# A change to a kernel

A Trainium2 kernel in raw Bass. Each change is traced through the code before it is run; then its result is given, and at the end why.

## The inputs

From the reference program:

~~~python
kernel_name = 'mk_xattn_ffn_d2_seqx_r8_659a2a'
~~~

The reference program's inputs, by name, type and shape:

~~~text
x: float32 [16, 56, 256]
ctx_2048: float32 [16, 1500, 256]
L0_xattn_Wq: float32 [256, 256]
L0_xattn_bq: float32 [256]
L0_xattn_Wkv: float32 [256, 512]
L0_xattn_bkv: float32 [512]
L0_xattn_Wp: float32 [256, 256]
L0_xattn_bp: float32 [256]
L0_ffn_gate_w: float32 [256, 32]
L0_ffn_wg: float32 [32, 256, 96]
L0_ffn_wu: float32 [32, 256, 96]
L0_ffn_wd: float32 [32, 96, 256]
L0_ffn_sg: float32 [256, 192]
L0_ffn_su: float32 [256, 192]
L0_ffn_sd: float32 [192, 256]
L1_xattn_decay: float32 []
L1_xattn_W_in: float32 [256, 256]
L1_xattn_b_in: float32 [256]
L1_xattn_W_out: float32 [256, 256]
L1_xattn_b_out: float32 [256]
L1_xattn_gamma: float32 [256]
L1_xattn_beta: float32 [256]
L1_ffn_router_w: float32 [8, 256]
L1_ffn_w1: float32 [8, 352, 256]
L1_ffn_w2: float32 [8, 256, 176]
~~~

## The kernel

This version passes the check below. Parts that the changes do not touch are left out, as marked.

~~~python
import math
from contextlib import ExitStack
import concourse.bass as bass
from concourse import mybir
BATCH, SEQ, DIM = 16, 56, 256
TOK = BATCH * SEQ
LCTX = 1500
NKEY = BATCH * LCTX
HEADS, HDIM = 16, 16
P = 128
NC = DIM // P
TT = 2 * SEQ
NTT = TOK // TT
HALF = TOK // 2
TPH = HALF // TT
KT = 125
# ... lines 17 to 19 left out
VGEN = 2 * GEN
CT = 24
# ... lines 22 to 24 left out
NQB = TOK // QB
# ... lines 26 to 42 left out
N_EXP0, N_SEL0, F0 = 32, 6, 96
N_ALL0 = N_EXP0 + 2
N_EXP1, N_SEL1, F1 = 8, 2, 176
HID0, HID1 = N_ALL0 * F0, N_EXP1 * F1
FT0, FT1 = -(-HID0 // P), -(-HID1 // P)
WGROUP = 6
BANK = 512
ROUND = 12582912.0
# ... lines 51 to 56 left out
def build(nc, t):
# ... lines 58 to 62 left out
    def semaphore(name):
        return stages[-1].enter_context(nc.semaphore(name))
# ... lines 65 to 72 left out
    def sbuf(st, name, shape, dt=f32):
        return st.enter_context(nc.sbuf_tensor(name, shape, dt))
    def psum(st, name, shape, dt=f32):
# ... lines 76 to 78 left out
    dve_wrote, pool_wrote, pe_wrote = semaphore("dve_wrote"), semaphore("pool_wrote"), semaphore("pe_wrote")
    def dve_done(ins):
        ins.then_inc(dve_wrote, 1)
        dve.wait_ge(dve_wrote, 1).then_inc(dve_wrote, -1)
    def pool_done(ins):
        ins.then_inc(pool_wrote, 1)
        pool.wait_ge(pool_wrote, 1).then_inc(pool_wrote, -1)
# ... lines 86 to 102 left out
    ident = sbuf(ctx, "ident", [P, P])
# ... lines 104 to 110 left out
    hT = sbuf(ctx, "hT", [P, NC, TOK])
# ... lines 112 to 137 left out
    def constants():
# ... lines 139 to 143 left out
        def dve_program():
            dve.wait_ge(ident_ready, 1).then_inc(ident_ready, -1)
            dve.tensor_copy(ident_b[:, :], ident[:, :]).then_inc(ident_b_ready, 1)
# ... lines 147 to 155 left out
    class LayerNorm:
        def __init__(self, st, x, h, tag):
            self.x, self.h = x, h
            self.stats = sbuf(st, "ln_stats" + tag, [TT, NTT, 6])
            self.mv = sbuf(st, "ln_mv" + tag, [TT, NTT, 2])
            self.std = sbuf(st, "ln_std" + tag, [TT, NTT])
            self.var_ready, self.std_ready = semaphore("var_ready" + tag), semaphore("std_ready" + tag)
# ... lines 163 to 172 left out
        def normal(self, tiles):
            std = self.std[:, tiles[0]:tiles[-1] + 1]
            dve.wait_ge(self.std_ready, 1).then_inc(self.std_ready, -1)
            dve_done(dve.reciprocal(std, std))
            for i in tiles:
                last = dve.tensor_scalar(self.h[:, i, :], self.x[:, i, :], self.mv[:, i, 0:1], self.std[:, i:i + 1],
                                         ALU.subtract, ALU.mult)
            return last
        def on_dve(self):
            self.sums(range(NTT))
            self.variance(range(NTT))
            return self.normal(range(NTT))
        def on_act(self, tiles=range(NTT)):
            std = self.std[:, tiles[0]:tiles[-1] + 1]
            act.wait_ge(self.var_ready, 1).then_inc(self.var_ready, -1)
            act.activation(std, std, ACT.Sqrt).then_inc(self.std_ready, 1)
# ... lines 189 to 226 left out
    def load_values(h, j):
        groups = CT // VGEN
# ... lines 229 to 255 left out
        part = vr[:, half * VTILES:(half + 1) * VTILES, :]
# ... lines 257 to 260 left out
        tiles = slice(half * VTILES, (half + 1) * VTILES)
# ... lines 262 to 265 left out
    def keys_and_values():
        st = ExitStack()
# ... lines 268 to 287 left out
        warm = sbuf(st, "warm", [1, 1])
# ... lines 289 to 297 left out
        GROUPS = NTT * HEADS
# ... lines 299 to 309 left out
        norm = LayerNorm(st, resid, h, "q")
# ... lines 311 to 321 left out
        wq_landed, h_ready, h_turned, hT_ready, q_ready, q_kept, sc_ready, sc_stored = (
# ... lines 323 to 373 left out
        class Count:
            def __init__(self):
                self.used = 0
# ... lines 377 to 413 left out
        def pe_program():
# ... lines 415 to 514 left out
            for n in range(NGEN):
                piece = pieces(n - 4)
                for p in range(2):
# ... lines 518 to 523 left out
                    if (n, p) == (0, 1):
                        pe.wait_ge(h_ready, 1).then_inc(h_ready, -1)
# ... lines 526 to 553 left out
        def dve_program():
# ... lines 555 to 558 left out
            def quantised(m):
# ... lines 560 to 562 left out
                made = dve.tensor_scalar(parts[n % 4][:, 2 * p:2 * p + 2, 0:DIM], scaled[m % 2][:, :, :], ROUND, ROUND,
                                         ALU.add, ALU.subtract)
                if p == 1:
                    made.then_inc(kr_ready, 1)
# ... lines 567 to 626 left out
            dve.scalar_tensor_tensor(bias[:, :], bias_part[2], ident[0:PARTS, 2:3], bias[:, :],
                                     ALU.mult, ALU.add).then_inc(bias_ready, 1)
# ... lines 629 to 631 left out
            norm.on_dve().then_inc(h_ready, 1)
# ... lines 633 to 638 left out
            for m in range(2 * NGEN):
# ... lines 640 to 660 left out
                dve.tensor_scalar(scale, amax[m % 2][:, :, :], 1.0 / QMAX, TINY, ALU.mult, ALU.max).then_inc(scale_step, 1)
# ... lines 662 to 670 left out
                dve.tensor_tensor(by_head(scaled[m % 2]), keys_of(m), per_head(inv, 2), ALU.mult).then_inc(x_done, 1)
# ... lines 672 to 698 left out
        def pool_program():
# ... lines 700 to 728 left out
            for n in range(NGEN):
                q4, r4 = by_head(kq[n % 2]), by_head(rest[n % 2])
                if n in (2, 3):
                    half = slice((n - 2) * GROUPS // 2, (n - 1) * GROUPS // 2)
                    if n == 2:
                        pool.wait_ge(ints_ready, 1).then_inc(ints_ready, -1)
                    made = pool.tensor_tensor(q_groups()[:, half, :], q_part(0)[:, half, :], per_group(q_sc)[:, half, :],
                                              ALU.mult)
                    if n == 3:
                        made.then_inc(qv_ready, 1)
                if n in (5, 6):
                    half = slice((n - 5) * GROUPS // 2, (n - 4) * GROUPS // 2)
                    if n == 5:
                        pool.wait_ge(qh_ready, 1).then_inc(qh_ready, -1)
                    made = pool.tensor_tensor(q_groups()[:, half, :], q_groups()[:, half, :], q_part(1)[:, half, :],
                                              ALU.subtract)
                    if n == 6:
                        made.then_inc(qr_ready, 1)
                if n in (8, 9):
                    half = slice((n - 8) * GROUPS // 2, (n - 7) * GROUPS // 2)
                    if n == 8:
                        pool.wait_ge(qm_ready, 1).then_inc(qm_ready, -1)
                    made = pool.tensor_tensor(q_part(3)[:, half, :], q_groups()[:, half, :], q_part(2)[:, half, :],
                                              ALU.subtract)
                    if n == 9:
                        made.then_inc(ql_ready, 1)
# ... lines 755 to 759 left out
                if n == 1:
                    pool.wait_ge(qi_ready, 1).then_inc(qi_ready, -1)
                    pool.tensor_tensor(q_groups(), q_groups(), per_group(q_amax), ALU.mult).then_inc(qs_ready, 1)
# ... lines 763 to 785 left out
        def act_program():
# ... lines 787 to 862 left out
            for n in range(NGEN + 4):
                if n == 3:
                    act.wait_ge(ints_ready, 1).then_inc(ints_ready, -1)
                    first = q_parts.rearrange("p (t x) -> p t x", t=NTT)[:, :, 0:HDIM]
# ... lines 867 to 897 left out
                if n == 0:
                    act.wait_ge(h_turned, 1).then_inc(h_turned, -1)
                    copy_transposed(hT, ps_q).then_inc(hT_ready, 1)
# ... lines 901 to 927 left out
    LAG = 5
    QUART = HALF // 2
    UNITS = NQB * NPIECE
    SCORES = NCH * UNITS
    EARLY = (1, 0, 1, 0, 1, 1, 0, 1, 1, 1, 1, 1)
# ... lines 933 to 937 left out
    def attention():
        st = ExitStack()
# ... lines 940 to 943 left out
        zeros = sbuf(st, "zeros", [KT, HALF], bf16)
# ... lines 945 to 950 left out
        one = sbuf(st, "one", [1, 1])
# ... lines 952 to 990 left out
        class Turn:
            def __init__(self):
                self.used, self.banks = 0, 4
# ... lines 994 to 996 left out
        def pieces(step, ahead, more):
            before = sum(EARLY) if ahead else 0
# ... lines 999 to 1097 left out
        def pe_program():
# ... lines 1099 to 1123 left out
            def piece(n, y):
                j, at, b = n // UNITS, n % UNITS // NQB, n % NQB
# ... lines 1126 to 1166 left out
            def clear_sums():
                for g in range(4):
                    pe.matmul(psav[g * QUAD:(g + 1) * QUAD, 0:HALF], zeros[:, 0:QUAD], zeros[:, :],
                              start=True, stop=True, tile_position=(0, g * QUAD))
# ... lines 1171 to 1228 left out
            def head(h1, h2, finished, y, more):
                first, second = h1 is not None, h2 is not None
                def step_sums(i, u, head_start):
                    at = i - LAG - (1 - i % 2)
# ... lines 1233 to 1293 left out
                if not first:
# ... lines 1295 to 1327 left out
        def act_program():
            def scores(i, u, v_used, both):
# ... lines 1330 to 1335 left out
                for g in range(2):
                    ready = pair_ready if both and g == 1 else s2_ready
                    act.wait_ge(ready, 1).then_inc(ready, -1)
                    act.activation(e[i % SLOTS][0:KT, g, :], score_bank(i, g, both)[0:KT, 0:HALF], ACT.Exp,
                                   scale=sk[u][:, i:i + 1]).then_inc(e_wrote, 1)
            def copy_sums():
                act.wait_ge(sums_done, 1).then_inc(sums_done, -1)
                act.wait_ge(av_stored, 128).then_inc(av_stored, -128)
                act.activation(av[:, :], psav[:, 0:HALF], ACT.Copy).then_inc(av_ready, 1)
            def head(h1, h2, finished, y, more):
                def chunk(j, u, head_start, last):
                    if h2 is None:
                        return
                    for i in range(CT):
                        scores(i, u, not head_start or finished is not None, h1 is None)
                        if head_start and finished is not None and i == LAG - 2:
# ... lines 1352 to 1357 left out
        def dve_program():
            turn = Turn()
            def piece(n, y):
                j, at, b = n // UNITS, n % UNITS // NQB, n % NQB
                ps = turn.next()
                dve.wait_ge(s1_ready, 1).then_inc(s1_ready, -1)
                top = dve.tensor_reduce(unit_max[:, b, j * NPIECE + at:j * NPIECE + at + 1], ps[:, 0:SB], axis=AX.X,
# ... lines 1365 to 1384 left out
            def value_sums(u, half):
                ps = turn.next()
                dve.wait_ge(vs_ready, 1).then_inc(vs_ready, -1)
                copied = dve.tensor_copy(zt[u][3 * QUAD:, half * CT // 2:(half + 1) * CT // 2, 0:HDIM],
                                         ps[3 * QUAD:, 0:VCOLS].rearrange("p (t d) -> p t d", d=HDIM))
                if half == 0:
# ... lines 1391 to 1395 left out
            def weights():
                dve_done(dve.memset(ones_c[:, :], 1.0))
                dve_done(dve.tensor_scalar(keep[:, :], ones_c[:, :], decay[:, 0:1], None, ALU.mult))
                dve_done(dve.tensor_tensor_scan(weight[:, :], keep[:, :], ones_c[:, :], 0.0, ALU.mult, ALU.add))
                dve_done(dve.tensor_reduce(wsum[:, :], weight[:, :], axis=AX.X, op=ALU.add))
                dve_done(dve.tensor_copy(keep[:, :], weight[:, ::-1]))
            def rounded(i):
                dve.wait_ge(e_odd, 1).then_inc(e_odd, -1)
                dve.tensor_scalar(r[i % SLOTS][:, :, :], e[i % SLOTS][0:KT, :, :], 1.0, HALFWORD, ALU.mult, ALU.add)\
                   .then_inc(r_odd, 1)
            def weigh_context(b, c):
# ... lines 1407 to 1409 left out
                dve_done(dve.tensor_tensor_reduce(out=prod[:, :], in0=cb[u][:, c, :], in1=keep[:, :], scale=1.0,
                                                  scalar=0.0, op0=ALU.mult, op1=ALU.add,
# ... lines 1412 to 1423 left out
            def scale_projection():
# ... lines 1425 to 1427 left out
                for c in range(NC):
                    last = dve.tensor_tensor(wp[:, c, :], wp[:, c, :], ps[:, c:c + 1].to_broadcast([P, DIM]), ALU.mult)
# ... lines 1430 to 1437 left out
            def normalise(c, g):
# ... lines 1439 to 1441 left out
                dve_done(dve.tensor_tensor(hT[0:rows, c, g * HALF:(g + 1) * HALF], raw[0:rows, g, :], ps[0:rows, 0:HALF],
                                           ALU.mult))
# ... lines 1444 to 1450 left out
            def kept_sums(j, i):
# ... lines 1452 to 1463 left out
                if (j, i) == (NCH - 1, CT - 8):
                    dve.wait_ge(bias_landed, 32).then_inc(bias_landed, -32)
                    dve.tensor_scalar(b_in[:, :], b_in[:, :], wsum[:, 0:1], None, ALU.mult).then_inc(b_in_ready, 1)
                if (j, i) == (NCH - 1, CT - 6):
                    add_bias()
            def last_head():
                dve.wait_ge(z_folded, 1).then_inc(z_folded, -1)
                dve_done(dve.reciprocal(attn_last[:, :], ps2[0][0:QUAD + HDIM, 0:HALF]))
                dve.wait_ge(av_folded, 1).then_inc(av_folded, -1)
                dve.tensor_tensor(attn_last[:, :], attn_last[:, :], ps2[1][0:QUAD + HDIM, 0:HALF], ALU.mult)\
                   .then_inc(last_ready, 1)
            def head(h1, h2, finished, y, more):
                first, second = h1 is not None, h2 is not None
                def chunk(j, u, head_start, last):
                    summed = value_steps(j, finished is not None, more) if (last if not second else first or not last) else ()
                    if not first and head_start:
                        turn.banks = 3
                        weights()
                    for i in range(CT):
                        step = j * CT + i
                        todo = pieces(step, finished is not None, more) if first else []
                        if not first and i % 2 == 1:
                            rounded(i)
                        if not first and i in WEIGHED:
                            weigh_context(j * 2 + WEIGHED.index(i) // NC, WEIGHED.index(i) % NC)
                        if not first:
                            kept_sums(j, i)
                        if first and step == MAIN:
                            head_max(h1)
                        if first and step == MAIN + 1:
                            high_part()
                        if first and step == MAIN + 3:
# ... lines 1496 to 1498 left out
                        if i in summed:
                            value_sums(1 - u, summed.index(i))
                        if first and head_start and finished is None and i == LAG - 1:
                            for half in range(2):
                                value_sums(u, half)
                        for ahead, n in todo[-1:]:
                            piece(n, 1 - y if ahead else y)
                        if first and step == MAIN + TURNED:
# ... lines 1507 to 1513 left out
            for g in range(2):
                lo = g * QUAD
                dve.tensor_tensor(fold[:, g, :], ident[:, lo:lo + HDIM], ident[:, lo + 2 * QUAD:lo + 2 * QUAD + HDIM], ALU.add)
                lo += HDIM
                last = dve.tensor_tensor(fold_z[:, g, :], ident[:, lo:lo + 1].to_broadcast([P, HDIM]),
                                         ident[:, lo + 2 * QUAD:lo + 2 * QUAD + 1].to_broadcast([P, HDIM]), ALU.add)
# ... lines 1520 to 1522 left out
            for m in range(NC):
                last = dve.tensor_scalar(mean[:, m, :], ps1[0][:, m * BATCH:(m + 1) * BATCH], b_in[:, m:m + 1], 1.0 / LCTX,
                                         ALU.add, ALU.mult)
# ... lines 1526 to 1529 left out
        def pool_program():
            def rounded(i):
                pool.wait_ge(e_ready, 1).then_inc(e_ready, -1)
                pool.tensor_scalar(r[i % SLOTS][:, :, :], e[i % SLOTS][0:KT, :, :], 1.0, HALFWORD, ALU.mult, ALU.add)\
                    .then_inc(r_ready, 1)
            def chunk(u, h, shared):
                for i in range(CT):
                    if not shared or i % 2 == 0:
                        rounded(i)
                    if h is not None and i in SCALED:
                        scaled_values(h, SCALED.index(i))
                    if h is not None and i in WHOLE:
                        if i == WHOLE[0]:
                            pool.wait_ge(v_free[1 - u], 1).then_inc(v_free[1 - u], -1)
                        whole_values(vt[1 - u], WHOLE.index(i))
            pool.sem_inc(v_free[1], 1)
            pool_done(pool.memset(zeros[:, :], 0.0))
            for u in range(2):
                pool_done(pool.memset(zt[u][:, :, :], 0.0))
                pool_done(pool.memset(zt[u][:, :, HDIM:], 1.0))
                pool_done(pool.affine_select(out=zt[u][:, :, HDIM:], in_=zt[u][:, :, HDIM:], compare_op=ALU.is_ge,
                                             fill=0.0, base=KT - 1, pattern=[[0, CT]], channel_multiplier=-1))
            pool.sem_inc(ones_ready, 1)
            pool_done(pool.memset(one[:, :], 1.0))
            pool_done(pool.memset(head_sel[:, :], 1.0))
            pool_done(pool.affine_select(out=head_sel[:, :], in_=head_sel[:, :], compare_op=ALU.is_ge, fill=0.0,
                                         base=0, pattern=[[1, DIM]], channel_multiplier=-HDIM))
            pool_done(pool.affine_select(out=head_sel[:, :], in_=head_sel[:, :], compare_op=ALU.is_ge, fill=0.0,
# ... lines 1558 to 1569 left out
    def half_tiles(g):
        return slice(g * TPH, (g + 1) * TPH)
    def turn_half(h, hT, ps, g):
        for c in range(NC):
            for i in range(TPH):
                last = pe.transpose(ps[:, 2 * g + c, i * TT:(i + 1) * TT], h[:, g * TPH + i, c * P:(c + 1) * P],
                                    ident[0:TT, 0:TT])
        return last
    def copy_half(hT, ps, g):
        for c in range(NC):
            last = act.activation(hT[:, c, g * HALF:(g + 1) * HALF], ps[:, 2 * g + c, 0:HALF], ACT.Copy)
        return last
    def project_half(hT, w, ps, g, width):
        to = routes(ps, g, width)
        for i in range(TPH):
            for c in range(NC):
                lo = g * HALF + i * TT
                last = pe.matmul(to[:, i, :], hT[:, c, lo:lo + TT], w[:, c, 0:width], start=(c == 0), stop=(c == NC - 1))
        return last
# ... lines 1589 to 1597 stand in the diff
            self.parts = sbuf(st, "comb_parts" + tag, [TT, NTT, n_exp, PARTS], bf16)
            self.combT = sbuf(st, "combT" + tag, [self.rows, TOK], bf16)
            (self.sel_ready, self.parts_ready, self.comb_turned, self.comb_ready, self.gate_full, self.w_full,
             self.up_full, self.gate_ready, self.w_read, self.hid_ready, self.dn_done) = (
                semaphore(n + tag) for n in ("sel_ready", "cparts_ready", "comb_turned", "comb_ready", "gate_full",
                                             "w_full", "up_full", "gate_ready", "w_read", "hid_ready", "dn_done"))
# ... lines 1604 to 1612 stand in the diff
                sp.dma_start(self.ffn.gu_w[:, lo:hi, :], w_gu[:, lo:hi, :]).then_inc(ld, 16)
                sp.dma_start(self.ffn.dn_w[:, lo:hi, :], w_dn[:, lo:hi, :]).then_inc(ld, 16)
        def on_pool(self):
            by_expert = self.sel[:, :].rearrange("p (e f) -> p e f", f=self.f)
            pool_done(pool.memset(by_expert, 1.0))
            pool_done(pool.affine_select(out=by_expert, in_=by_expert, compare_op=ALU.is_ge, fill=0.0, base=0,
                                         pattern=[[-PARTS, self.n], [0, self.f]], channel_multiplier=1))
# ... lines 1620 to 1627 left out
        def turn_weights(self, g):
            pe.wait_ge(self.parts_ready, 1).then_inc(self.parts_ready, -1)
            for i in range(TPH):
                last = pe.transpose(self.ffn.ps_turn[0:self.rows, i * TT:(i + 1) * TT],
                                    self.parts[:, g * TPH + i, :, :].rearrange("p e r -> p (e r)"), ident_b[0:TT, 0:TT])
            last.then_inc(self.comb_turned, 1)
        def copy_weights(self, g):
# ... lines 1635 to 1641 stand in the diff
                    at = c * 2 * P + lo
                    last = pe.matmul(ps[0:n, 0:HALF], ffn.gu_w[:, x, at:at + n], hT[:, c, g * HALF:(g + 1) * HALF],
                                     start=(c == 0), stop=(c == NC - 1))
                return last
            def spread(x, n, g):
# ... lines 1647 to 1653 stand in the diff
                if used is not None and g == 1 and x in (WGROUP - 1, 2 * WGROUP - 1):
                    pe_done(last)
                    pe.sem_inc(used, 1)
                    pe.sem_inc(self.dn_done, 1)
                else:
                    last.then_inc(self.dn_done, 1)
            def clear_sums(g):
                for i in range(g * TPH // 2, (g + 1) * TPH // 2):
# ... lines 1662 to 1711 stand in the diff
            x = resid[:, half_tiles(g), :]
            dve_done(dve.tensor_tensor(x, x, self.ffn.ps_down[:, half_tiles(g), :], ALU.add))
    class HiddenLayers:
        def __init__(self, st, psa, psb):
# ... lines 1716 to 1727 stand in the diff
        def on_dve(vals, mask, g):
            for i in range(g * TPH, (g + 1) * TPH):
                last = dve.max(top[:, i, :], vals[:, i, :])
            dve_done(last)
            for i in range(g * TPH, (g + 1) * TPH):
                last = dve.match_replace(out=marked[:, i, :], in_to_replace=top[:, i, :], in_values=vals[:, i, :],
                                         imm_value=-3.0e38)
            dve_done(last)
            tiles = half_tiles(g)
            dve_done(dve.tensor_tensor(mask[:, tiles, :], marked[:, tiles, pad:], vals[:, tiles, pad:], ALU.not_equal))
        return top, on_dve
    PAD0, PAD1 = 8 - N_SEL0, 8 - N_SEL1
    def over_tokens(v, width):
        return v[:, :].rearrange("p (o d) -> p o d", o=1).to_broadcast([TT, TPH, width])
    def per_token(v, width):
        return v.rearrange("p (t o) -> p t o", o=1).to_broadcast([TT, TPH, width])
    class FirstBlock:
        def __init__(self, st, h, hT, ps, psb, experts):
            self.h, self.hT, self.ps, self.experts = h, hT, ps, experts
            self.psp = psb[0:TT, :, :].rearrange("p b (i n) -> p (b i) n", n=DIM)
            self.gw = sbuf(st, "gate_w", [P, NC, N_EXP0])
            self.score = sbuf(st, "score", [TT, NTT, N_EXP0 + PAD0])
            self.mask = sbuf(st, "mask0", [TT, NTT, N_EXP0])
# ... lines 1751 to 1756 stand in the diff
        def on_pe(self, part, g):
            if part == 2:
                pe.wait_ge(self.h_ready, 1).then_inc(self.h_ready, -1)
                turn_half(self.h, self.hT, self.ps, g).then_inc(self.h_turned, 1)
            if part == 3:
                if g == 0:
                    pe.wait_ge(self.gw_landed, 16).then_inc(self.gw_landed, -16)
                pe.wait_ge(self.hT_ready, 1).then_inc(self.hT_ready, -1)
                project_half(self.hT, self.gw, self.ps, g, N_EXP0).then_inc(self.gated, 1)
# ... lines 1766 to 1782 stand in the diff
            tiles = range(g * TPH, (g + 1) * TPH)
            comb, score, mask = (x[:, half_tiles(g), :] for x in (self.experts.comb, self.score, self.mask))
            total = self.total[:, half_tiles(g)]
            if part == 0:
                self.norm.sums(tiles)
# ... lines 1788 to 1794 stand in the diff
                dve_done(dve.tensor_tensor(mask, mask, score[:, :, PAD0:], ALU.mult))
                dve_done(dve.tensor_reduce(total, mask, axis=AX.X, op=ALU.add))
            if part == 5:
                dve_done(dve.tensor_scalar(total, total, 1e-20, None, ALU.add))
                dve_done(dve.reciprocal(total, total))
                dve_done(dve.tensor_tensor(comb[:, :, 0:N_EXP0], mask, per_token(total, N_EXP0), ALU.mult))
                self.experts.split_weights(g)
# ... lines 1802 to 1804 left out
    class SecondBlock:
        def __init__(self, st, h, hT, ps, experts):
            self.h, self.hT, self.ps, self.experts = h, hT, ps, experts
            self.psp = ps[0:TT, :, :].rearrange("p b (i n) -> p (b i) n", n=DIM)
            self.sel = sbuf(st, "sel", [BATCH, TOK])
            self.z = sbuf(st, "z", [TT, NTT, DIM])
            self.gamma = sbuf(st, "gamma", [TT, DIM])
            self.beta = sbuf(st, "beta", [TT, DIM])
            self.rw = sbuf(st, "router_w", [P, NC, N_EXP1])
            self.logit = sbuf(st, "logit", [TT, NTT, N_EXP1 + PAD1])
            self.diff = sbuf(st, "diff", [TT, NTT, N_EXP1])
            self.mask = sbuf(st, "mask1", [TT, NTT, N_EXP1])
            self.total = sbuf(st, "total1", [TT, NTT])
            self.norm_z, self.norm_y, self.norm_1 = (
                LayerNorm(st, x, y, tag) for x, y, tag in ((resid, self.z, "z"), (self.z, h, "y"), (resid, h, "1")))
            self.top, self.choose = top_mask(st, "1", N_EXP1, PAD1)
            (self.rw_landed, self.gb_landed, self.sel_ready, self.resid_ready, self.summed, self.h_ready, self.h_turned,
             self.hT_ready, self.routed, self.diff_ready, self.exp_ready) = (
                semaphore(n) for n in ("rw_landed", "gb_landed", "sel_ready", "resid_ready", "summed", "h1_ready",
                                       "h1_turned", "hT1_ready", "routed", "diff_ready", "exp_ready"))
        def on_pe(self, part, g):
            if part == 1:
                if g == 0:
                    pe.wait_ge(self.sel_ready, 1).then_inc(self.sel_ready, -1)
                pe.wait_ge(self.resid_ready, 1).then_inc(self.resid_ready, -1)
                for i in range(g * TPH, (g + 1) * TPH):
                    last = pe.matmul(self.psp[:, i, :], self.sel[:, i * TT:(i + 1) * TT], summary[:, :], start=True,
                                     stop=True)
                last.then_inc(self.summed, 1)
            if part == 7:
                pe.wait_ge(self.h_ready, 1).then_inc(self.h_ready, -1)
                turn_half(self.h, self.hT, self.ps, g).then_inc(self.h_turned, 1)
            if part == 8:
                if g == 0:
                    pe.wait_ge(self.rw_landed, 16).then_inc(self.rw_landed, -16)
                pe.wait_ge(self.hT_ready, 1).then_inc(self.hT_ready, -1)
                project_half(self.hT, self.rw, self.ps, g, N_EXP1).then_inc(self.routed, 1)
# ... lines 1842 to 1854 stand in the diff
            if part == 9:
# ... lines 1856 to 1861 stand in the diff
            tiles, of = range(g * TPH, (g + 1) * TPH), half_tiles(g)
            x, z, h = resid[:, of, :], self.z[:, of, :], self.h[:, of, :]
            if part == 0:
                dve.sem_inc(self.resid_ready, 1)
                self.norm_z.sums(tiles)
            if part == 1:
                self.norm_z.variance(tiles)
            if part == 2:
                dve_done(self.norm_z.normal(tiles))
# ... lines 1871 to 1875 left out
            if part == 4:
                dve_done(self.norm_y.normal(tiles))
                if g == 0:
                    dve.wait_ge(self.gb_landed, 32).then_inc(self.gb_landed, -32)
                dve_done(dve.tensor_tensor(h, h, over_tokens(self.gamma, DIM), ALU.mult))
# ... lines 1881 to 1886 left out
            if part == 7:
                self.norm_1.normal(tiles).then_inc(self.h_ready, 1)
            logit, diff, mask = (y[:, of, :] for y in (self.logit, self.diff, self.mask))
            total = self.total[:, of]
            if part == 9:
                dve.wait_ge(self.routed, 1).then_inc(self.routed, -1)
                dve_done(dve.tensor_copy(logit[:, :, PAD1:], routes(self.ps, g, N_EXP1)))
                self.choose(self.logit, self.mask, g)
                dve.tensor_tensor(diff, logit[:, :, PAD1:], self.top[:, of, PAD1:PAD1 + 1]
                                  .to_broadcast([TT, TPH, N_EXP1]), ALU.subtract).then_inc(self.diff_ready, 1)
            if part == 10:
                dve.wait_ge(self.exp_ready, 1).then_inc(self.exp_ready, -1)
                dve_done(dve.tensor_tensor(diff, diff, mask, ALU.mult))
                dve_done(dve.tensor_reduce(total, diff, axis=AX.X, op=ALU.add))
                dve_done(dve.reciprocal(total, total))
                dve_done(dve.tensor_tensor(self.experts.comb[:, of, :], diff, per_token(total, N_EXP1), ALU.mult))
                self.experts.split_weights(g)
    def epilogue():
        st = ExitStack()
        h = sbuf(st, "h0", [TT, NTT, DIM])
        ps, psb = psum(st, "ps_a", [P, 4, BANK]), psA
# ... lines 1908 to 1919 stand in the diff
            sp.dma_start(two_.rw[:, :, :], halves_of(t["router_wT"])).then_inc(two_.rw_landed, 16)
            sp.dma_start(two_.gamma[:, :], bcast(t["L1_xattn_gamma"], TT)).then_inc(two_.gb_landed, 16)
            sp.dma_start(two_.beta[:, :], bcast(t["L1_xattn_beta"], TT)).then_inc(two_.gb_landed, 16)
            second.on_sp(t["gu1"], t["dn1"], tiles_used)
            for g in range(2):
                sp.wait_ge(out_ready, 1).then_inc(out_ready, -1)
# ... lines 1926 to 1931 stand in the diff
            pool_done(pool.affine_select(out=sel[:, :], in_=sel[:, :], compare_op=ALU.is_ge, fill=0.0,
                                         base=0, pattern=[[1, TOK]], channel_multiplier=-SEQ))
            pool.affine_select(out=sel[:, :], in_=sel[:, :], compare_op=ALU.is_ge, fill=0.0, base=SEQ - 1,
# ... lines 1935 to 1976 stand in the diff
                one.on_dve(part, 0)
                if part == 2:
                    one.add_projection(1)
                    dve.sem_inc(one.psp_read, 1)
                    dve.memset(first.comb[:, :, N_EXP0:], 1.0)
# ... lines 1982 to 1988 stand in the diff
        pe_program()
        act_program()
        dve_program()
        st.close()
    stage(epilogue)
    ctx.close()
def kernel(**inputs):
# ... lines 1996 to 1999 left out
    def tiles(w, n):
        w = np.concatenate([w, np.zeros((n * P - w.shape[0], w.shape[1]), w.dtype)])
# ... lines 2002 to 2009 left out
    g1, u1 = (a["L1_ffn_w1"][:, i * F1:(i + 1) * F1].reshape(-1, DIM).T for i in range(2))
# ... lines 2011 to 2034 left out
~~~

## The check

Each version is built for the chip and then run in the instruction-level simulator with its race detector on. The run must end, and the outputs must be finite and agree with the reference within bounds. A version can fail by a data race, a semaphore race, a deadlock, NaN or inf, wrong values, a read of memory that it has not written, or a refusal by the build. The simulator fills memory that was never written with NaN and refuses most reads of bytes that still belong to an earlier tile.

## Change 1, to the kernel above

~~~diff
--- before.py
+++ after.py
@@ -1589,9 +1589,12 @@
     def routes(ps, g, width):
         return ps[0:TT, 2 * g, :].rearrange("p (i n) -> p i n", n=BANK // TPH)[:, :, 0:width]
     class Experts:
-        def __init__(self, st, tag, n_exp, f, ffn):
+        def __init__(self, st, tag, n_exp, f, ffn, always=0):
             self.n, self.f, self.ffn = n_exp, f, ffn
             self.tiles = [(lo, min(P, n_exp * f - lo)) for lo in range(0, n_exp * f, P)]
+            chosen = (n_exp - always) * f // P
+            self.order = [x for x in range(chosen, len(self.tiles))] + [x for x in range(chosen)]
+            self.plain = len(self.tiles) - chosen
             self.rows = n_exp * PARTS
             self.sel = sbuf(st, "sel" + tag, [self.rows, n_exp * f], bf16)
             self.comb = sbuf(st, "comb" + tag, [TT, NTT, n_exp])
@@ -1604,9 +1607,10 @@
             self.w_ld = [semaphore(f"w_ld{tag}{i}") for i in range(-(-len(self.tiles) // WGROUP))]
         def steps(self):
             count = len(self.tiles)
-            return [(g * count + x, x, self.tiles[x][1], g) for g in range(2) for x in range(count)]
+            return [(g * count + k, k, x, self.tiles[x][1], g) for g in range(2) for k, x in enumerate(self.order)]
         def on_sp(self, w_gu, w_dn, used=None):
-            for i, ld in enumerate(self.w_ld):
+            groups = sorted(enumerate(self.w_ld), key=lambda group: self.order.index(group[0] * WGROUP))
+            for i, ld in groups:
                 lo, hi = i * WGROUP, min((i + 1) * WGROUP, len(self.tiles))
                 if used is not None:
                     sp.wait_ge(used, 1).then_inc(used, -1)
@@ -1635,7 +1639,7 @@
             act.wait_ge(self.comb_turned, 1).then_inc(self.comb_turned, -1)
             act.activation(self.combT[:, g * HALF:(g + 1) * HALF], self.ffn.ps_turn[0:self.rows, 0:HALF], ACT.Copy)\
                .then_inc(self.comb_ready, 1)
-        def on_pe(self, hT, beside, used=None):
+        def on_pe(self, hT, beside, weights_made, used=None):
             ffn = self.ffn
             def inner(ps, x, n, g, lo):
                 for c in range(NC):
@@ -1647,7 +1651,9 @@
                 lo = self.tiles[x][0]
                 pe.matmul(ffn.ps_w[0:n, 0:HALF], self.sel[:, lo:lo + n], self.combT[:, g * HALF:(g + 1) * HALF],
                           start=True, stop=True).then_inc(self.w_full, 1)
-            def down(h, x, n, g):
+            def down(h, k, x, n, g):
+                if k == 0:
+                    clear_sums(g)
                 for i in range(TPH):
                     last = pe.matmul(ffn.ps_down[:, g * TPH + i, :], ffn.hid[h % 2][0:n, i * TT:(i + 1) * TT],
                                      ffn.dn_w[0:n, x, :], start=False, stop=False, skip_group_check=True)
@@ -1662,50 +1668,64 @@
                     pe.matmul(ffn.ps_down[:, 2 * i:2 * i + 2, :].rearrange("p i n -> p (i n)"), ffn.zeros[:, 0:TT],
                               ffn.zeros[:, :], start=True, stop=True)
             before = None
-            for h, x, n, g in self.steps():
+            for h, k, x, n, g in self.steps():
+                def inner_up():
+                    if h > 0:
+                        pe.wait_ge(self.hid_ready, 1).then_inc(self.hid_ready, -1)
+                    inner(ffn.ps_up, x, n, g, P).then_inc(self.up_full, 1)
                 if g == 0 and x % WGROUP == 0:
                     pe.wait_ge(self.w_ld[x // WGROUP], 32).then_inc(self.w_ld[x // WGROUP], -32)
                 if h > 0:
                     pe.wait_ge(self.w_read, 1).then_inc(self.w_read, -1)
                 inner(ffn.ps_gate, x, n, g, 0).then_inc(self.gate_full, 1)
-                if x == 0:
+                if k < self.plain:
+                    inner_up()
+                elif k == self.plain:
+                    inner_up()
+                    weights_made(g)
                     if g == 0:
                         pe.wait_ge(self.sel_ready, 1).then_inc(self.sel_ready, -1)
-                    clear_sums(g)
                     pe.wait_ge(self.comb_ready, 1).then_inc(self.comb_ready, -1)
-                spread(x, n, g)
-                if h > 0:
-                    pe.wait_ge(self.hid_ready, 1).then_inc(self.hid_ready, -1)
-                inner(ffn.ps_up, x, n, g, P).then_inc(self.up_full, 1)
+                    spread(x, n, g)
+                else:
+                    spread(x, n, g)
+                    inner_up()
                 if h > 0:
                     down(*before)
-                beside(g, x)
-                before = h, x, n, g
+                beside(g, k)
+                before = h, k, x, n, g
             pe.wait_ge(self.w_read, 1).then_inc(self.w_read, -1)
             pe.wait_ge(self.hid_ready, 1).then_inc(self.hid_ready, -1)
             down(*before)
         def on_act(self, beside):
             ffn = self.ffn
-            for h, x, n, g in self.steps():
+            for h, k, x, n, g in self.steps():
                 act.wait_ge(self.gate_full, 1).then_inc(self.gate_full, -1)
                 act.activation(ffn.gate[0:n, :], ffn.ps_gate[0:n, 0:HALF], ACT.Silu).then_inc(self.gate_ready, 1)
-                beside(g, x)
+                beside(g, k)
         def on_dve(self, beside):
             ffn, count = self.ffn, len(self.tiles)
-            for h, x, n, g in self.steps():
+            for h, k, x, n, g in self.steps():
+                weighted = ffn.gate if k < self.plain else ffn.weighted[h % 2]
                 dve.wait_ge(self.gate_ready, 1).then_inc(self.gate_ready, -1)
-                dve.wait_ge(self.w_full, 1).then_inc(self.w_full, -1)
-                dve_done(dve.tensor_tensor(ffn.weighted[h % 2][0:n, :], ffn.ps_w[0:n, 0:HALF], ffn.gate[0:n, :], ALU.mult))
-                dve.sem_inc(self.w_read, 1)
+                if k >= self.plain:
+                    dve.wait_ge(self.w_full, 1).then_inc(self.w_full, -1)
+                    dve_done(dve.tensor_tensor(weighted[0:n, :], ffn.ps_w[0:n, 0:HALF], ffn.gate[0:n, :], ALU.mult))
+                    dve.sem_inc(self.w_read, 1)
                 if h >= 2 and h != count + 1:
                     dve.wait_ge(self.dn_done, 1).then_inc(self.dn_done, -1)
                 dve.wait_ge(self.up_full, 1).then_inc(self.up_full, -1)
-                dve.tensor_tensor(ffn.hid[h % 2][0:n, :], ffn.ps_up[0:n, 0:HALF], ffn.weighted[h % 2][0:n, :], ALU.mult)\
-                   .then_inc(self.hid_ready, 1)
+                made = dve.tensor_tensor(ffn.hid[h % 2][0:n, :], ffn.ps_up[0:n, 0:HALF], weighted[0:n, :], ALU.mult)
+                if k >= self.plain:
+                    made.then_inc(self.hid_ready, 1)
+                else:
+                    dve_done(made)
+                    dve.sem_inc(self.w_read, 1)
+                    dve.sem_inc(self.hid_ready, 1)
                 if h == count:
                     dve.wait_ge(self.dn_done, 1).then_inc(self.dn_done, -1)
                     self.add_sums(0)
-                beside(g, x)
+                beside(g, k)
             dve.wait_ge(self.dn_done, 2).then_inc(self.dn_done, -2)
             self.add_sums(1)
         def add_sums(self, g):
@@ -1716,12 +1736,16 @@
             self.gu_w = sbuf(st, "gu_w", [P, FT0, NC * 2 * P])
             self.dn_w = sbuf(st, "dn_w", [P, FT0, DIM])
             self.zeros = sbuf(st, "ffn_zeros", [P, BANK], bf16)
+            self.warm, self.warmed = sbuf(st, "ffn_warm", [1, 16]), 0
             self.gate = sbuf(st, "gate", [P, HALF])
             self.weighted = [sbuf(st, f"weighted{u}", [P, HALF]) for u in range(2)]
             self.hid = [sbuf(st, f"hid{u}", [P, HALF]) for u in range(2)]
             self.ps_down = psa[0:TT, :, :].rearrange("p b (i n) -> p (b i) n", n=DIM)
             self.ps_gate, self.ps_w, self.ps_up = (psb[:, i, :] for i in range(3))
             self.ps_turn = psb[:, 3, :].bitcast(bf16)
+        def warm_up(self, function):
+            self.warmed += 1
+            act.activation(self.warm[:, self.warmed - 1:self.warmed], ident[0:1, 0:1], function)
     def top_mask(st, tag, n, pad):
         top = sbuf(st, "top" + tag, [TT, NTT, 8])
         marked = sbuf(st, "marked" + tag, [TT, NTT, n + pad])
@@ -1751,6 +1775,7 @@
             self.total = sbuf(st, "total0", [TT, NTT])
             self.norm = LayerNorm(st, resid, h, "0")
             self.top, self.choose = top_mask(st, "0", N_EXP0, PAD0)
+            self.half_made = semaphore("half_made")
             (self.gw_landed, self.h_ready, self.h_turned, self.hT_ready, self.gated, self.pad_ready, self.score_ready,
              self.psp_read) = (semaphore(n) for n in ("gw_landed", "h0_ready", "h0_turned", "hT0_ready", "gated0",
                                                       "pad_ready", "score_ready", "psp_read"))
@@ -1766,17 +1791,23 @@
             if part == 5:
                 self.experts.turn_weights(g)
         def on_act(self, part, g):
+            warm_up = self.experts.ffn.warm_up
             if part == 1:
                 self.norm.on_act(range(g * TPH, (g + 1) * TPH))
+                if g == 1:
+                    warm_up(ACT.Silu)
             if part == 3:
                 act.wait_ge(self.h_turned, 1).then_inc(self.h_turned, -1)
                 copy_half(self.hT, self.ps, g).then_inc(self.hT_ready, 1)
+                if g == 0:
+                    warm_up(ACT.Sigmoid)
             if part == 4:
                 if g == 0:
                     act.wait_ge(self.pad_ready, 1).then_inc(self.pad_ready, -1)
                 act.wait_ge(self.gated, 1).then_inc(self.gated, -1)
                 act.activation(self.score[:, half_tiles(g), PAD0:], routes(self.ps, g, N_EXP0), ACT.Sigmoid)\
                    .then_inc(self.score_ready, 1)
+                warm_up(ACT.Silu)
             if part == 5:
                 self.experts.copy_weights(g)
         def on_dve(self, part, g):
@@ -1788,7 +1819,10 @@
             if part == 1:
                 self.norm.variance(tiles)
             if part == 2:
-                self.norm.normal(tiles).then_inc(self.h_ready, 1)
+                dve_done(self.norm.normal(tiles))
+                dve.sem_inc(self.h_ready, 1)
+                if g == 0:
+                    dve.sem_inc(self.half_made, 1)
             if part == 4:
                 dve.wait_ge(self.score_ready, 1).then_inc(self.score_ready, -1)
                 self.choose(self.score, self.mask, g)
@@ -1842,13 +1876,15 @@
             if part == 10:
                 self.experts.turn_weights(g)
         def on_act(self, part, g):
-            tiles = range(g * TPH, (g + 1) * TPH)
+            tiles, warm_up = range(g * TPH, (g + 1) * TPH), self.experts.ffn.warm_up
             if part == 1:
                 self.norm_z.on_act(tiles)
             if part == 3:
                 self.norm_y.on_act(tiles)
             if part == 6:
                 self.norm_1.on_act(tiles)
+            if part in (1, 3, 6):
+                warm_up(ACT.Silu)
             if part == 8:
                 act.wait_ge(self.h_turned, 1).then_inc(self.h_turned, -1)
                 copy_half(self.hT, self.ps, g).then_inc(self.hT_ready, 1)
@@ -1856,6 +1892,7 @@
                 diff = self.diff[:, half_tiles(g), :]
                 act.wait_ge(self.diff_ready, 1).then_inc(self.diff_ready, -1)
                 act.activation(diff, diff, ACT.Exp).then_inc(self.exp_ready, 1)
+                warm_up(ACT.Silu)
             if part == 10:
                 self.experts.copy_weights(g)
         def on_dve(self, part, g):
@@ -1908,12 +1945,15 @@
         ffn = HiddenLayers(st, ps, psb)
         tiles_used = semaphore("tiles_used")
         pool_done(pool.memset(ffn.zeros[:, :], 0.0))
-        first, second = Experts(st, "0", N_ALL0, F0, ffn), Experts(st, "1", N_EXP1, F1, ffn)
+        first, second = Experts(st, "0", N_ALL0, F0, ffn, N_ALL0 - N_EXP0), Experts(st, "1", N_EXP1, F1, ffn)
         one, two_ = FirstBlock(st, h, hT, ps, psb, first), SecondBlock(st, h, hT, ps, second)
         out_ready, out_stored = semaphore("out_ready"), semaphore("out_stored")
-        FIRST, SECOND = 6, 11
-        def part_of(x, count, every):
-            return x // every if x % every == 0 and x // every < count else None
+        FIRST = 6
+        def parts_behind(block, at):
+            def beside(g, k):
+                for part, half in at[g].get(k, ()):
+                    block[g](part, half)
+            return beside
         def sp_program():
             sp.dma_start(one.gw[:, :, :], halves_of(t["L0_ffn_gate_w"])).then_inc(one.gw_landed, 16)
             first.on_sp(t["gu0"], t["dn0"])
@@ -1926,6 +1966,7 @@
                 sp.dma_start(token_tiles(t["out"])[:, half_tiles(g), :], resid[:, half_tiles(g), :]).then_inc(out_stored, 16)
             sp.wait_ge(out_stored, 32).then_inc(out_stored, -32)
         def pool_program():
+            pool.wait_ge(one.half_made, 1).then_inc(one.half_made, -1)
             first.on_pool()
             sel = two_.sel
             pool_done(pool.memset(sel[:, :], 1.0))
@@ -1935,42 +1976,45 @@
                                pattern=[[-1, TOK]], channel_multiplier=SEQ).then_inc(two_.sel_ready, 1)
             second.on_pool()
         def pe_program():
-            def beside_first(g, x):
-                if g == 0 and part_of(x, FIRST, 2) is not None:
-                    one.on_pe(part_of(x, FIRST, 2), 1)
-                if g == 1 and part_of(x, SECOND, 2) is not None:
-                    two_.on_pe(part_of(x, SECOND, 2), 0)
-            def beside_second(g, x):
-                if g == 0 and part_of(x, SECOND, 1) is not None:
-                    two_.on_pe(part_of(x, SECOND, 1), 1)
-            for part in range(FIRST):
+            def weights_first(g):
+                if g == 0:
+                    one.on_pe(5, 0)
+            def weights_second(g):
+                if g == 1:
+                    two_.on_pe(10, 1)
+            beside_first = parts_behind((one.on_pe, two_.on_pe),
+                                        ({4: [(2, 1)], 6: [(3, 1)], 10: [(5, 1)]},
+                                         {1: [(1, 0)], 12: [(7, 0)], 14: [(8, 0)], 18: [(10, 0)]}))
+            beside_second = parts_behind((two_.on_pe, two_.on_pe), ({1: [(1, 1)], 7: [(7, 1)], 8: [(8, 1)]}, {}))
+            for part in range(FIRST - 1):
                 one.on_pe(part, 0)
             pe.wait_ge(one.psp_read, 1).then_inc(one.psp_read, -1)
-            first.on_pe(hT, beside_first, tiles_used)
-            second.on_pe(hT, beside_second)
+            first.on_pe(hT, beside_first, weights_first, tiles_used)
+            second.on_pe(hT, beside_second, weights_second)
         def act_program():
-            def beside_first(g, x):
-                if g == 0 and part_of(x, FIRST, 2) is not None:
-                    one.on_act(part_of(x, FIRST, 2), 1)
-                if g == 1 and part_of(x, SECOND, 2) is not None:
-                    two_.on_act(part_of(x, SECOND, 2), 0)
-            def beside_second(g, x):
-                if g == 0 and part_of(x, SECOND, 1) is not None:
-                    two_.on_act(part_of(x, SECOND, 1), 1)
-            for part in range(FIRST):
+            beside_first = parts_behind((one.on_act, two_.on_act),
+                                        ({first.plain: [(5, 0), (1, 1)], 5: [(3, 1)], 7: [(4, 1)], 11: [(5, 1)]},
+                                         {2: [(1, 0)], 6: [(3, 0)], 10: [(6, 0)], 13: [(8, 0)], 16: [(9, 0)],
+                                          19: [(10, 0)]}))
+            beside_second = parts_behind((two_.on_act, two_.on_act),
+                                         ({1: [(1, 1)], 3: [(3, 1)], 6: [(6, 1)], 8: [(8, 1)], 10: [(9, 1)]},
+                                          {0: [(10, 1)]}))
+            ffn.warm_up(ACT.Sqrt)
+            for part in range(FIRST - 1):
                 one.on_act(part, 0)
             first.on_act(beside_first)
             second.on_act(beside_second)
         def dve_program():
-            def beside_first(g, x):
-                if g == 0 and part_of(x, FIRST, 2) is not None:
-                    one.on_dve(part_of(x, FIRST, 2), 1)
-                if g == 1 and part_of(x, SECOND, 2) is not None:
-                    two_.on_dve(part_of(x, SECOND, 2), 0)
-            def beside_second(g, x):
-                if g == 0 and part_of(x, SECOND, 1) is not None:
-                    two_.on_dve(part_of(x, SECOND, 1), 1)
-                if g == 1 and x == 0:
+            beside_first = parts_behind((one.on_dve, two_.on_dve),
+                                        ({0: [(0, 1)], 1: [(1, 1)], 3: [(2, 1)], 7: [(4, 1)], 9: [(5, 1)]},
+                                         {0: [(0, 0)], 1: [(1, 0)], 3: [(2, 0)], 5: [(3, 0)], 7: [(4, 0)], 8: [(5, 0)],
+                                          9: [(6, 0)], 11: [(7, 0)], 15: [(9, 0)], 17: [(10, 0)]}))
+            beside_second = parts_behind((two_.on_dve, two_.on_dve),
+                                         ({0: [(0, 1), (1, 1)], 1: [(2, 1)], 2: [(3, 1)], 3: [(4, 1)], 4: [(5, 1)],
+                                           5: [(6, 1)], 6: [(7, 1)], 9: [(9, 1)], 10: [(10, 1)]}, {}))
+            def beside_second_and_store(g, k):
+                beside_second(g, k)
+                if g == 1 and k == 0:
                     dve.sem_inc(out_ready, 1)
             one.add_projection(0)
             for part in range(FIRST):
@@ -1982,7 +2026,7 @@
                     dve.memset(two_.logit[:, :, 0:PAD1], 3.0e38)
                     dve.memset(one.score[:, :, 0:PAD0], 3.0).then_inc(one.pad_ready, 1)
             first.on_dve(beside_first)
-            second.on_dve(beside_second)
+            second.on_dve(beside_second_and_store)
             dve.sem_inc(out_ready, 1)
         sp_program()
         pool_program()
~~~

### Trace

1. The diff, in order.
- `Experts.__init__`: adds `always`, `order` and `plain`.
- `steps`: yields (h, k, x, n, g). `on_sp`: loads weight groups in visiting order.
- `on_pe`: adds a `weights_made` callback. `clear_sums(g)` moves into `down` at k == 0, and for k up to `plain` `inner_up` precedes or replaces `spread`. Touches `ps_gate`, `ps_w`, `ps_up`, `ps_down`, `zeros`, `w_read`, `hid_ready`, `sel_ready`, `comb_ready`.
- `on_act`/`on_dve`: k is passed to `beside`; plain tiles multiply `ps_up` by `ffn.gate` directly.
- `HiddenLayers`: adds `warm` [1,16] and `warm_up`.
- `FirstBlock`/`SecondBlock`: warm-ups, and semaphore `half_made`.
- `epilogue`: fixed schedules for block parts; Pool waits for `half_made`; part 5 of half 0 moves inside `first`.

2. Order and shapes. For `first`, 34*96 = 3264 columns give 26 tiles, the last with 64 rows. `chosen` = 32*96//128 = 24, exactly the end of expert 31. `order` = 24, 25, 0..23 and `plain` = 2. Tiles 24 and 25 hold only the experts whose `comb` columns are set by `dve.memset(first.comb[:, :, N_EXP0:], 1.0)`, so skipping the weight is numerically right. For `second`, 8*176 = 1408 gives 11 tiles, `chosen` = 11, `plain` = 0.

3. Weight loads. Groups start at tiles 0, 6, 12, 18, 24, with order indices 2, 8, 14, 20, 0. SP loads group 4 first, and PE waits for `w_ld[4]` at x = 24, then `w_ld[0]` at x = 0. Is x = 25 covered? Yes, by group 4. Reuse by `second`: `used` rises after `down` for x = 5 and x = 11 in g = 1. By then all gate and up reads of those tiles have been issued ahead on PE, and `pe_done(last)` precedes the increment. Closed.

4. Handshake, by hand. PE h=0: gate, up, no down. DVE h=0: `gate_ready`, `up_full`, `hid[0]`, then `dve_done(made)`, `w_read` +1, `hid_ready` +1. PE h=1: takes `w_read`, gate, takes `hid_ready`, up, `down` of h=0. DVE h=2 takes `dn_done` for h=0, issued in PE h=1. At h=26 DVE takes the counts of 24 and 25, h=27 takes none, and h=28 takes that of 26. The end takes 50 and 51. Each `w_read` and `hid_ready` has one consumer, with the last pair after the loop. Can ACT overwrite `gate` before a plain DVE read? The next gate waits for `w_read`, raised after `made`. Closed.

5. Weights for half 0. PE h=2: gate, up, `one.on_pe(5, 0)`, `sel_ready`, `comb_ready`, spread. ACT's `{first.plain: [(5, 0), (1, 1)]...` comes after Silu of h=2, whose `gate_full` is already issued. It takes `comb_turned` and gives `comb_ready`. DVE did part 5 before `first.on_dve`. No cycle.

6. Schedules as possible cycles. First, g=0: variance DVE@1, Sqrt ACT@2, normal DVE@3, transpose PE@4, copy ACT@5, project PE@6, sigmoid ACT@7, choose DVE@7, split DVE@9, turn PE@10, copy ACT@11. DVE raises `w_read` and `hid_ready` before its `beside`, so each edge points to an item that can be reached.
For g=1, block two runs DVE@1, ACT@2, DVE@3, DVE@5, ACT@6, DVE@7, DVE@9, ACT@10, DVE@11, PE@12, ACT@13, PE@14, DVE@15, ACT@16, DVE@17, PE@18, ACT@19.
Second, g=0: DVE@0 variance, ACT@1, DVE@1; DVE@2, ACT@3, DVE@3; DVE@5, ACT@6, DVE@6; PE@7, ACT@8, PE@8, DVE@9, ACT@10, DVE@10. Then `weights_second(1)` at g=1, k=0 precedes the `comb_ready` wait, and ACT's (10,1) stands after its Silu. No deadlock appears in the printed lines.

7. PSUM. `ps_down` packs two tiles per bank: half 0 uses banks 0 and 1, half 1 banks 2 and 3. Could `clear_sums(0)` at h=1 meet the sigmoid's read of bank 0? DVE took `score_ready` in part 4 before giving `w_read` for h=0, which PE takes first. Closed. `clear_sums(1)` at h=27 comes long after block one's use of banks 2 and 3. `ps_gate` in psb is guarded by `psp_read`.

8. Warm-ups. Calls: 1 Sqrt, two for block one half 0, two for half 1, eight for block two; 13 of 16 slots. Input `ident[0:1, 0:1]` and output are both SBUF, legal for ScalarE, and each call writes its own column. The bytes are never read.

9. The other operand of the moved `clear_sums` is `ffn.zeros`. The writer is Pool: `pool_done(pool.memset(ffn.zeros[:, :], 0.0))`. `pool_done` makes only Pool wait; it signals nobody else. Who tells PE? Before the change, PE at x == 0 executed `pe.wait_ge(self.sel_ready, 1)` and then `clear_sums(g)`. `sel_ready` belongs to the selector matrix that Pool builds in `first.on_pool()`, after the memset, so that wait also covered `zeros`.
Now `clear_sums(0)` is reached through `down(*before)` with k == 0, in PE step h=1. The `sel_ready` wait stands under `elif k == self.plain` at h=2. The read of `zeros` moved one step ahead of its only printed guard.

10. Is there another path from Pool to PE before h=1? PE's earlier waits are `h_ready` (DVE), `gw_landed` (SP), `hT_ready` (ACT), `psp_read` (DVE), `w_ld[4]` (SP), `w_read` and `hid_ready` (DVE). ACT waits on `var_ready`, `h_turned`, `pad_ready`, `gated` and `gate_full`. `pad_ready` comes from a DVE memset. `half_made` goes from DVE to Pool, the wrong direction. A stage boundary would lie before the memset, which is issued inside `epilogue`. The bodies of `sums`, `variance`, `add_projection` and `split_weights` are left out, so a Pool wait inside one of them cannot be excluded; the printed semaphores suggest none. The Trainium skill's architecture overview says that engines run in parallel and synchronize only through semaphores, so a memset that usually ends early is still unordered.

11. Remaining places. The h=2 `sel_ready` wait correctly covers `sel` for `spread`, and `clear_sums(1)` at h=27 and both clears in `second` come after it. Only the first clear is exposed.

12. Weighing. Counts, schedules, banks and plain-tile arithmetic close. One fault stands: the Pool write of `ffn.zeros` against the PE read at h=1 of `first`, with no printed semaphore path. Timing would probably leave the values right, so the expected first failure is the race detector's report of an unordered SBUF write and read.

Verdict before the run: it fails with a data race (chance of passing: 14 in 100).

### Result

The version failed with a data race.

~~~text
RaceCondition: Single-core race (core 0)
READ(ffn_zeros) without proper synchronization with prior op WRITE(ffn_zeros) which is Pool instruction #3913, but this READ is only synchronized with Pool instructions through #3912.
Prior Instruction I-97814 :  PL Memset out=[dt.bfloat16@ffn_zeros_set:[[512, 128], [1, 512]]] mode=Const constant=0  update:S[pool_wrote]++1
Current Instruction I-97888 :  PE Matmult out=[dt.float32@ps_a_set:[[2048, 112], [1, 512]]] in=[dt.bfloat16@ffn_zeros_set:[[512, 128], [1, 512]], dt.bfloat16@ffn_zeros_set:[[512, 128], [1, 112]]] start_tensor_calc=True stop_tensor_calc=True tile_size=(128, 128) tile_position=(0, 0) 
~~~

## Trying a fix

Steps 9 and 10 found this: the WRITE(ffn_zeros) is Pool memset #3913, while PE's clear Matmult is ordered with Pool only through #3912. The writer must precede a signal that PE takes before the clear; on DVE, `h_ready` and `psp_read` supply that without another semaphore.

~~~diff
--- before.py
+++ after.py
@@ -1945,5 +1945,5 @@
         ffn = HiddenLayers(st, ps, psb)
         tiles_used = semaphore("tiles_used")
-        pool_done(pool.memset(ffn.zeros[:, :], 0.0))
+        dve_done(dve.memset(ffn.zeros[:, :], 0.0))
         first, second = Experts(st, "0", N_ALL0, F0, ffn, N_ALL0 - N_EXP0), Experts(st, "1", N_EXP1, F1, ffn)
         one, two_ = FirstBlock(st, h, hT, ps, psb, first), SecondBlock(st, h, hT, ps, second)
~~~

DVE completes the memset before it gives `h_ready` and `psp_read`, and PE takes both before `first.on_pe`, so every clear follows the write. No buffer, semaphore or count is added, and no signal is moved. The remaining risk is a second fault in the large rescheduling that this race hid, such as a deadlock or a PSUM hazard resting on left-out lines. The printed handshakes close, so a pass is more likely. Chance of passing: 80 in 100.

The patched version passed the check.

The pass confirms that DVE's `dve_done` followed by its increments orders the memset before `clear_sums(0)`; the patched version was not run on a chip. The patch cures the fault and keeps the whole schedule. It gives up Pool's running of this memset beside DVE, which now does it before `add_projection(0)`. A semaphore raised by Pool after its memset and taken by PE before `first.on_pe` would be another place; no run tested it.

## Why change 1 failed

The rule is in the Trainium skill's architecture overview: engines run in parallel and synchronise only through semaphores. `pool_done` raises a semaphore that only Pool waits on, so it publishes nothing to PE. Before the change, `pe.wait_ge(self.sel_ready, 1)` stood just ahead of `clear_sums(g)` and covered `zeros` as well as the selector.

A chip has the same unordered pair. An early matmul would put products of stale bytes into `ps_down`. Whether timing ever exposes it there is not run.

The trace in hindsight. The forecast before the run was right, by the real cause. Step 9 decided it, by placing the `zeros` read at h=1 and its guard at h=2; step 10 found no other path from Pool to PE. Recounting gives the same values: 26 and 11 tiles, `plain` 2 and 0, 13 warm-up calls in 16 columns, and `dn_done` taken for 24 and 25 at h=26 and for 50 and 51 at the end. Step 9 relied on the `sel_ready` increment, whose lines are partly left out. Step 10 left open a Pool wait hidden in unprinted bodies; the race detector's report closes that doubt. The pass of the patched version agrees with steps 3 to 8, which found no second fault. Step 12's remark that timing would probably leave the values right was a guess, and the results do not test it.

To carry over. When a call moves ahead of a semaphore wait, list every buffer that the wait covered by producer order, not only the one it is named for. Here `sel_ready` also covered `zeros`, and the producer's own `pool_done` signalled no other engine.
